# A change to a kernel

A Trainium2 kernel in raw Bass. Each change is traced through the code before it is run; then its result is given, and at the end why.

## The kernel

This version passes the check below. Parts that the changes do not touch are left out, as marked.

~~~python
import numpy as np
import concourse.bass as bass
from concourse import mybir
from concourse.alu_op_type import AluOpType as ALU
ACT = mybir.ActivationFunctionType
AX = mybir.AxisListType
F32 = mybir.dt.float32
F32R = mybir.dt.float32r
BF16 = mybir.dt.bfloat16
I32 = mybir.dt.int32
U32 = mybir.dt.uint32
P = 128
# ... lines 13 to 15 left out
class Region:
    def __init__(self, nc, start, end):
        self.nc, self.at, self.end = nc, start, end
    def place(self, name, shape, dtype):
        size = int(np.prod(shape[1:])) * (2 if dtype == BF16 else 4)
        t = self.nc.alloc_sbuf_tensor_at(name, shape, dtype, offset=self.at)
        self.at += (size + 63) // 64 * 64
        assert self.at <= self.end, (name, self.at, self.end)
        return t
def sweep(eng, base, pairs, body, stages=3, beside=()):
    lag = stages // 2 * 2
    for k in range(lag):
        body(base + k, k % 2, [n <= k for n in range(stages)])
        if k < len(beside):
            beside[k]()
    with eng.Fori(lag // 2, pairs) as j:
        body(base + j * 2, 0, [True] * stages)
        body(base + j * 2 + 1, 1, [True] * stages)
    for k in range(stages - 1):
        body(base + pairs * 2 + k, k % 2, [n > k for n in range(stages)])
def decoder_layer(nc, x, ctx, wq, wk, wv, wo, last_k, last_v, xq, xk, xv, xo, xb,
                  sw1, sb1, sw2, sb2, rw, rb, ew1, eb1, ew2, eb2, out):
    B, L, D = x.shape
    TOK = B * L
    NT = TOK // P
    TB = L // P
    W1, H, DH = last_k.shape
    W = W1 + 1
    DC = D // P
    CK, CD = ctx.shape[1:]
    XA = xq.shape[1]
    XH = 16
    XD = XA // XH
    HP = XA // P
# ... lines 50 to 52 left out
    E, _, FF = ew1.shape
    KF = FF // P
    BLOCKS = (2 * TOK) // P + 2 * E
# ... lines 56 to 63 stand in the diff
    top = nc.sbuf_usable_end
    keep = Region(nc, base, base + 24 * 1024)
    X = keep.place("X", [P, NT, D], F32)
# ... lines 67 to 74 stand in the diff
    zeros = keep.place("zeros", [P, D], F32)
    shared_b1 = keep.place("shared_b1", [P, KF], F32)
    rb_all = keep.place("rb_all", [P, E], F32)
    r1 = keep.at
# ... lines 79 to 82 left out
    PLACES = 3
    WN = 2 * KF * D
# ... lines 85 to 91 stand in the diff
    b1_all = reg.place("b1_all", [P, 2, FF], F32)
    b2_all = reg.place("b2_all", [P, 2, D], F32)
    reg = Region(nc, r2, r3)
# ... lines 95 to 98 left out
    reg = Region(nc, r3, top)
# ... lines 100 to 108 left out
    xn = reg.place("xn", [P, D], F32)
# ... lines 110 to 116 left out
    V = [reg.place(f"V{i}", [P, H, HROW], F32) for i in range(2)]
# ... lines 118 to 126 left out
    reg = Region(nc, r1, r2)
# ... lines 128 to 134 left out
    reg = Region(nc, r3b, top)
    VZ = P + 2 * CK + P
    VB = reg.place("VB", [P, HP, B, VZ], F32)
    reg = Region(nc, r2, r3)
    xv_sb = reg.place("xv_sb", [P, 2, XA], F32)
    w4 = reg.place("w4", [P, 4, DC, D], F32)
    xq_sb = reg.place("xq_sb", [P, DC, XA], F32)
# ... lines 142 to 149 stand in the diff
    xt2l = reg.place("xt2l", [P, DC, P], F32R)
    negm2 = reg.place("negm2", [P, XH], F32)
    den2 = reg.place("den2", [P, 2, XH], F32)
    prob2 = [reg.place(f"prob2_{i}", [P, XH, CK], F32) for i in range(2)]
    pth = reg.place("pth", [P, FC, P], F32R)
    ptl = reg.place("ptl", [P, FC, P], F32R)
    x3t = reg.place("x3t", [P, DC, P], F32)
# ... lines 157 to 163 stand in the diff
    htl = reg.place("htl", [P, KF, GN], F32R)
    xf_sb = reg.place("xf_sb", [P, D], F32)
    fxh = reg.place("fxh", [P, DC, P], F32R)
# ... lines 167 to 193 stand in the diff
        return sems[name]
# ... lines 195 to 199 left out
    passed = sem("passed")
    def pass_waits(eng):
        eng.sem_inc(passed, 1)
    ld = {n: sem("ld_" + n) for n in ("x", "w4", "ctx", "last", "lastv", "xq", "xk", "xv", "xo",
# ... lines 204 to 208 left out
    p_pe, p_act, p_dve = sem("p_pe"), sem("p_act"), sem("p_dve")
    wo_padded = sem("wo_padded")
    ks_hi, ks_lo, ks_dup = sem("ks_hi"), sem("ks_lo"), sem("ks_dup")
    a_names = ("ln", "xn", "xT", "xh", "xl", "qkv", "hi", "lo", "v", "qT", "qE", "qO", "kT",
               "kA", "kD", "pA", "pD", "S", "max", "exp", "tr", "ev0", "ev1", "pv", "rc", "rd", "rT", "rS", "on", "oh",
               "ol", "op", "x1")
    a = {n: sem("a_" + n) for n in a_names}
# ... lines 216 to 225 stand in the diff
    f_x, f_st = sem("f_x"), sem("f_st")
    h_names = ("xT", "xh", "xl", "up", "act", "hh", "hl", "dn", "y")
    h = {n: sem("h_" + n) for n in h_names}
    ld_b, ld_b_pool = sem("ld_b"), sem("ld_b_pool")
    g_y = [sem(f"g_y{t}") for t in range(NT)]
    g_add, g_done = sem("g_add"), sem("g_done")
    credited = [*a.values(), *c.values(), *f.values(), *a_vp, f_st]
    C = CREDIT
    block_ctx = nc.Block()
    block = block_ctx.__enter__()
    CH_WT, CH_WO, CH_CT, CH_KI, CH_WQ, CH_K, CH_V, CH_A, CH_VW = 0, 2, 3, 4, 5, 7, 9, 11, 19
    CHUNKS = 25
    HALF = FL // 2
# ... lines 239 to 242 left out
    def _(sp):
# ... lines 244 to 261 left out
        def prev_values(t, k):
            sp.wait_ge(a["pv"], C + 8 * t - 8)
            pass_waits(sp)
            if k == 0:
                sp.wait_ge(made, 3)
                sp.wait_ge(v_made, 6)
                src = vinit[W:P, :, :]
            else:
                sp.wait_ge(a["v"], C + t)
                src = V[1 - k % 2][W:P, :, :]
            for n in range(2):
                half = vprev[k % 2][n * W:(n + 1) * W, n:H:2, :]
                sp.dma_start(half, src[:, n:H:2, :]).then_inc(a_vp[k % 2], 16)
        with sp.Fori(0, B) as b:
            prev_values(b * TB, 0)
            prev_values(b * TB + 1, 1)
            with sp.Fori(1, TB // 2) as j:
                prev_values(b * TB + j * 2, 2)
# ... lines 280 to 308 stand in the diff
        sp.wait_ge(f["xT"], C + 2)
# ... lines 310 to 320 stand in the diff
        for s in credited:
            pool.sem_inc(s, C)
        steps = 0
        def did(ins):
            nonlocal steps
            steps += 1
            ins.then_inc(made_steps, 1)
# ... lines 328 to 368 left out
        def inverse_deviation(st, s, t):
            pool.wait_ge(s, C + t * 4 + 3)
# ... lines 371 to 386 stand in the diff
            if on[3]:
                pool.wait_ge(c["rd"], C + i - 2)
                pr = prob2[1 - par][:, :, :]
# ... lines 390 to 403 stand in the diff
                pool.tensor_tensor(xt, xt, shared_b2[:, :], ALU.add).then_inc(c["b2"], 1)
            if on[0]:
# ... lines 406 to 453 stand in the diff
    BANKS = ((PQ[0][:, 0, :], 0, 6), (PQ[0][:, 1, :], 6, 12), (PQ[1][:, 0, :], 12, XH))
    cross_x = PQ[1][:, 1, 0:D]
    cross_t = (PQ[2][:, 0, :], PQ[2][:, 1, :], PQ[3][:, 0, :])
    TCH = ((0, 4), (4, 8), (8, FC))
    cross_o = PQ[3][:, 1, 0:D]
    cross_l = PQ[3][:, 1, 512 - E:512]
    cross_x3 = PQ[1][:, 1, D:2 * D]
    up = PQ[0]
# ... lines 462 to 491 left out
    def _(pe):
# ... lines 493 to 507 left out
        ps = begins(CH_WO)
# ... lines 509 to 514 left out
        ps = begins(CH_CT)
# ... lines 516 to 521 left out
        ps = begins(CH_KI)
# ... lines 523 to 536 left out
        for first, w_sb, s in ((CH_K, xk_sb, "xk"), (CH_V, xv_sb, "xv")):
# ... lines 538 to 559 left out
        for n, (b, c0) in enumerate(VW_CH):
            ps = begins(CH_VW + n)
            for ch in range(c0, min(c0 + 4, FC)):
                M = vw_rows(ch)
# ... lines 564 to 574 left out
        def self_attention(i, par, on, starts=0):
# ... lines 576 to 672 left out
        def cross(i, par, on):
# ... lines 674 to 684 left out
            if on[1]:
                pe.wait_ge(c["xn"], C + i)
                pe.wait_ge(c["xl"], C + i - 1)
                pe.wait_ge(c["x3"], C + i - 5)
# ... lines 689 to 691 left out
            if on[4]:
# ... lines 693 to 698 stand in the diff
                        M = vw_rows(n)
# ... lines 700 to 702 left out
            if on[5]:
                pe.wait_ge(c["xn3"], C + i - 4)
# ... lines 705 to 710 left out
            if on[3]:
                pe.wait_ge(c["nrm"], C + i - 2)
                flat = prob2[1 - par][:, :, :].rearrange("p h k -> p (h k)")
                for k, (c0, c1) in enumerate(TCH):
                    pe.wait_ge(c["pl"], C + (i - 4) * 3 + k + 1)
                    for n in range(c0, c1):
                        M = vw_rows(n)
                        last = pe.transpose(cross_t[k][0:M, (n - c0) * P:(n - c0 + 1) * P], flat[:, n * P:n * P + M], ident[:, :])
                    last.then_inc(c["pT"], 1)
            if on[5]:
# ... lines 721 to 729 stand in the diff
            pe.wait_ge(c["x3c"], C + NT)
# ... lines 731 to 772 left out
        def routed_down(e, i):
# ... lines 774 to 776 left out
            for k in range(KF):
                at = DC * FF + k * D
                last = split_product(pe, down_y, (hth[:, k, 0:P], htl[:, k, 0:P]),
                                     [wts[:, place, part, at:at + D] for part in range(2)], k == 0, k == KF - 1)
            last.then_inc(f["dn"], 1)
        def routed_turns(i):
            for n in range(2):
                pe.wait_ge(f["act"], C + i * 2 + n + 1)
# ... lines 785 to 817 stand in the diff
                routed_transposes(i + 1)
                routed_down(e, i - 1)
                routed_turns(i)
            begin = end
        routed_down(E - 1, begin - 1)
# ... lines 823 to 829 left out
    def _(act):
# ... lines 831 to 852 left out
        for first in (CH_K, CH_V):
            for ch in range(2):
                act.wait_ge(p_pe, first + ch + 1)
                for q in range(2):
                    for r in range(2):
                        half = slice(r * XD, (r + 1) * XD)
                        src = PQ[(first + ch) % 4][half, 0, q * B * CK:(q + 1) * B * CK].rearrange("p (b k) -> p b k", b=B)
# ... lines 860 to 865 left out
        for n in range(8):
            b, ch, half = n // 4, n // 2 % 2, n % 2
            act.wait_ge(p_pe, CH_A + n + 1)
            copy(Ah[:, b, ch, half * HALF:(half + 1) * HALF].rearrange("p (a n) -> p a n", a=2),
                 PQ[(CH_A + n) % 4][:, :, 0:HALF // 2]).then_inc(p_act, 1)
# ... lines 871 to 882 stand in the diff
        def self_attention(i, par, on, starts=0):
            keys = self_qkv[:, 0, :].rearrange("p (c n) -> p c n", c=4)
            for u in range(8):
                w = u - 2
                n, is_on, _ = unit(i, par, on, w)
# ... lines 888 to 931 left out
        def cross(i, par, on):
            if on[6]:
                act.wait_ge(c["xn3"], C + i - 5)
                copy(XN3[:, bass.ds(i - 6, 1), :].rearrange("p t d -> p (t d)"), XN3c[:, :]).then_inc(c["x3c"], 1)
            if on[2]:
                act.wait_ge(c["rd"], C + i - 2)
                act.wait_ge(c["pT"], C + (i - 3) * 3)
            for k, (ps, h0, h1) in enumerate(BANKS):
                if on[2]:
                    act.wait_ge(c["max"], C + (i - 2) * 3 + k + 1)
                    for h in range(h0, h1):
                        last = nc.scalar.activation(prob2[par][:, h, :], ps[:, (h - h0) * CK:(h - h0 + 1) * CK], ACT.Exp,
                                                    bias=negm2[:, h:h + 1], accum_out=den2[:, 0, h:h + 1])
                    last.then_inc(c["exp"], 1)
                if on[1] and k == 0:
                    act.wait_ge(c["xT"], C + i)
                    act.wait_ge(c["S"], C + (i - 1) * 3)
                    copy(xt2h[:, :, :], cross_x.rearrange("p (c n) -> p c n", c=DC)).then_inc(c["xh"], 1)
            if on[5]:
                act.wait_ge(c["x3T"], C + i - 4)
                copy(x3t[:, :, :], cross_x3.rearrange("p (c n) -> p c n", c=DC)).then_inc(c["x3"], 1)
            if on[3]:
                act.wait_ge(c["o"], C + i - 3)
                for k, (c0, c1) in enumerate(TCH):
                    act.wait_ge(c["pT"], C + (i - 3) * 3 + k + 1)
                    if k < 2:
                        last = copy(pth[:, c0:c1, :], cross_t[k].rearrange("p (a n) -> p a n", a=4))
                    else:
                        copy(pth[:, c0, :], cross_t[k][:, 0:P])
                        last = copy(pth[0:FLAST, c0 + 1, :], cross_t[k][0:FLAST, P:2 * P])
                    last.then_inc(c["ph"], 1)
# ... lines 963 to 971 left out
        def group_gelu(g):
            for pair, bank in enumerate(pair_banks):
                act.wait_ge(h["up"], 4 * g + pair + 1)
                for k in range(2):
                    half = bank[:, k * GN:(k + 1) * GN]
                    kf = 2 * pair + k
                    nc.scalar.activation(half, half, ACT.Gelu, bias=shared_b1[:, kf:kf + 1]).then_inc(h["act"], 1)
                if pair:
                    group_high(g, pair - 1)
# ... lines 981 to 990 stand in the diff
            act.wait_ge(f["add"], C + i * 2 + n + 1)
            act.wait_ge(f["hT"], C + i * 2)
            nc.scalar.activation(hact[:, n * 512:(n + 1) * 512], up[:, n, :], ACT.Gelu).then_inc(f["act"], 1)
# ... lines 994 to 1004 left out
        total = act.value_load(ends[0:1, E - 1:E], min_val=2 * E, max_val=BLOCKS)
# ... lines 1006 to 1017 left out
    def _(dve):
# ... lines 1019 to 1041 left out
        for first in (CH_K, CH_V):
            for ch in range(2):
                dve.wait_ge(p_pe, first + ch + 1)
                for q in range(2):
                    for r in range(2):
                        half = slice(r * XD, (r + 1) * XD)
                        src = PQ[(first + ch) % 4][half, 1, q * B * CK:(q + 1) * B * CK].rearrange("p (b k) -> p b k", b=B)
# ... lines 1049 to 1054 left out
        for n in range(8):
            b, ch, half = n // 4, n // 2 % 2, n % 2
            cols = slice(half * HALF, (half + 1) * HALF)
            dve.wait_ge(p_act, CH_A + n + 1)
# ... lines 1059 to 1066 stand in the diff
            else:
                less_high(VWl[:, b, c0, :], ps[:, 0, 0:D], VWh[:, b, c0, :])
                last = less_high(VWl[0:FLAST, b, c0 + 1, :], ps[0:FLAST, 0, D:2 * D], VWh[0:FLAST, b, c0 + 1, :])
            last.then_inc(p_dve, 1)
        def layer_norm_steps(o, tile, st, s, free):
            def moments(t):
                pass_waits(dve)
# ... lines 1074 to 1098 left out
        def self_attention(i, par, on, starts=0):
            keys = self_qkv[:, 1, :].rearrange("p (c n) -> p c n", c=4)
            for u in range(8):
# ... lines 1102 to 1116 left out
                    dve.tensor_tensor(o_sb[:, :, :], self_o, o_sb[:, :, :], ALU.mult).then_inc(a["on"], 1)
# ... lines 1118 to 1149 left out
                if on[2] and u == 6:
                    dve.wait_ge(a["op"], C + i - 1)
                    xt = tile_of(i - 2)
                    dve.tensor_tensor(xt, self_m[:, 0:D], xt, ALU.add).then_inc(a["x1"], 1)
                if on[0] and u == 7:
                    dve.wait_ge(a["kT"], C + i + 1)
                    dve.tensor_copy(kst[par][:, 4:8, W:KW], keys).then_inc(a["kD"], 1)
        dve.tensor_copy(before_of(kst[0]), twice(kinit[:, :, :])).then_inc(a_k0, 1)
# ... lines 1158 to 1163 stand in the diff
                    return
                dve.wait_ge(c["ph"], C + (i - 4) * 3 + k + 1)
                c0, c1 = TCH[k]
                if k < 2:
                    last = less_high(ptl[:, c0:c1, :], cross_t[k].rearrange("p (a n) -> p a n", a=4), pth[:, c0:c1, :])
# ... lines 1169 to 1172 left out
            def peak(k):
                if not on[2]:
                    return
                ps, h0, h1 = BANKS[k]
                dve.wait_ge(c["exp"], C + (i - 3) * 3 + k + 1)
# ... lines 1178 to 1193 stand in the diff
            if on[5]:
                dve.wait_ge(c["x3c"], C + i - 5)
                normalized3(i - 5).then_inc(c["xn3"], 1)
            if on[0]:
                moments(i)
                variance(i)
# ... lines 1200 to 1206 stand in the diff
                moments3(t)
                variance3(t)
            if on[2]:
                dve.wait_ge(c["exp"], C + (i - 1) * 3)
                dve.wait_ge(c["nrm"], C + i - 2)
                dve.reciprocal(den2[:, 1, :], den2[:, 0, :]).then_inc(c["rd"], 1)
            if on[0]:
# ... lines 1214 to 1295 stand in the diff
        def group_low(g, pair):
# ... lines 1297 to 1299 left out
        def group_rows(g):
            for m, bank in enumerate(tile_banks):
                t = GT * g + m
                dve.wait_ge(h["dn"], t + 1)
                dve.wait_ge(c["b2"], C + t + 1)
                dve.tensor_tensor(X[:, t, :], bank, X[:, t, :], ALU.add).then_inc(h["y"], 1)
# ... lines 1306 to 1322 stand in the diff
        def routed_rows(e, i):
            dve.wait_ge(f["dn"], C + i + 1)
            dve.wait_ge(f_st, i * 16 + C)
            dve.tensor_tensor(y_sb[:, :], down_y, b2_all[:, e % 2, :], ALU.add).then_inc(f["y"], 1)
        def routed(e, i, rows):
            for n in range(2):
                dve.wait_ge(f["up"], C + i * 2 + n + 1)
                dve.tensor_tensor(up[:, n, :], up[:, n, :], b1_all[:, e % 2, n * 512:(n + 1) * 512], ALU.add).then_inc(f["add"], 1)
# ... lines 1331 to 1395 left out
~~~

## The check

Each version is built for the chip and then run in the instruction-level simulator with its race detector on. The run must end, and the outputs must be finite and agree with the reference within bounds. A version can fail by a data race, a semaphore race, a deadlock, NaN or inf, wrong values, a read of memory that it has not written, or a refusal by the build. The simulator fills memory that was never written with NaN and refuses most reads of bytes that still belong to an earlier tile.

## Change 1, to the kernel above

~~~diff
--- before.py
+++ after.py
@@ -56,8 +56,10 @@
     HROW = 32
     HG = H * HROW // P
     KW = P + W
-    slot_x = nc.dram_tensor("slot_x", [(BLOCKS + 2) * P, D], F32, kind="Internal").ap()
-    slot_y = nc.dram_tensor("slot_y", [BLOCKS * P, D], F32, kind="Internal").ap()
+    CAP = TOK // P
+    SLOTS = E * CAP + 2
+    slot_x = nc.dram_tensor("slot_x", [SLOTS * P, D], F32, kind="Internal").ap()
+    slot_y = nc.dram_tensor("slot_y", [SLOTS * P, D], F32, kind="Internal").ap()
     xf = x.rearrange("b l d -> (b l) d").rearrange("(t p) d -> p t d", p=P)
     of = out.rearrange("b l d -> (b l) d").rearrange("(t p) d -> p t d", p=P)
     base = (nc.sbuf_base + 63) // 64 * 64
@@ -67,8 +69,8 @@
     ident = keep.place("ident", [P, P], F32)
     identb = keep.place("identb", [P, P], BF16)
     window = keep.place("window", [P, 2 * KW], BF16)
-    ones = keep.place("ones", [P, P], F32)
-    before = keep.place("before", [P, P], F32)
+    ones = keep.place("ones", [P, P], BF16)
+    before = keep.place("before", [P, P], BF16)
     rw_sb = keep.place("rw_sb", [P, DC, E], F32)
     minus_half = keep.place("minus_half", [P, 1], F32)
     b_out = keep.place("b_out", [P, D], F32)
@@ -85,7 +87,7 @@
     GT = 2
     GN = GT * P
     GROUPS = NT // GT
-    FRONT = 5
+    FRONT = 4
     reg = Region(nc, r1, r3)
     raw = reg.place("raw", [P, WN], F32)
     wts = reg.place("wts", [P, PLACES, 2, WN], F32R)
@@ -142,8 +144,27 @@
     wo_pad = reg.place("wo_pad", [P, DC, H, HROW], F32)
     reg = Region(nc, r3, top)
     XN3 = reg.place("XN3", [P, NT, D], F32)
+    logits = reg.place("logits", [P, NT, E], F32)
+    best = reg.place("best", [P, NT, 8], F32)
+    dest = reg.place("dest", [P, NT, 2], I32)
+    gate = reg.place("gate", [P, NT, 2], F32)
+    besti = reg.place("besti", [P, 8], U32)
+    bestf = reg.place("bestf", [P, 2], F32)
+    hot = reg.place("hot", [P, 2, E], F32)
+    prod = reg.place("prod", [P, 2, E], F32)
+    slot8 = reg.place("slot8", [P, E], F32)
+    base8 = reg.place("base8", [P, E], F32)
+    iota8 = reg.place("iota8", [P, E], F32)
+    sel = reg.place("sel", [P, E], BF16)
+    cum = [reg.place(f"cum{i}", [P, E], BF16) for i in range(2)]
+    counts = [reg.place(f"counts{i}", [1, E], F32) for i in range(5)]
+    countsi = [reg.place(f"countsi{i}", [1, E], I32) for i in range(2)]
+    ends = reg.place("ends", [1, E], I32)
+    iotab = reg.place("iotab", [1, BLOCKS + 2], F32)
+    later = reg.place("later", [1, BLOCKS + 2, E], F32)
+    tablef = reg.place("tablef", [1, BLOCKS + 2], F32)
+    table = reg.place("table", [1, BLOCKS + 2], I32)
     r3c = reg.at
-    logits = reg.place("logits", [P, NT, E], F32)
     XN3c = reg.place("XN3c", [P, D], F32)
     xn2 = reg.place("xn2", [P, D], F32)
     xt2h = reg.place("xt2h", [P, DC, P], F32R)
@@ -157,7 +178,7 @@
     stats2 = reg.place("stats2", [P, 16], F32)
     stats3 = reg.place("stats3", [P, 16], F32)
     shared_b2 = reg.place("shared_b2", [P, D], F32)
-    reg = Region(nc, r3c + NT * E * 4, top)
+    reg = Region(nc, r3c, top)
     gxh = reg.place("gxh", [P, DC, GN], F32R)
     gxl = reg.place("gxl", [P, DC, GN], F32R)
     hth = reg.place("hth", [P, KF, GN], F32R)
@@ -167,27 +188,16 @@
     fxl = reg.place("fxl", [P, DC, P], F32R)
     hact = reg.place("hact", [P, FF], F32)
     y_sb = reg.place("y_sb", [P, D], F32)
-    e8 = [reg.place(f"e8_{i}", [P, NT, E], F32) for i in range(6)]
-    s16 = [reg.place(f"s16_{i}", [P, NT], F32) for i in range(4)]
-    run = [reg.place(f"run{i}", [P, NT, E], F32) for i in range(3)]
-    best = reg.place("best", [P, NT, 8], F32)
-    besti = reg.place("besti", [P, NT, 8], U32)
-    bestf = reg.place("bestf", [P, NT, 2], F32)
-    gate = reg.place("gate", [P, NT, 2], F32)
-    destf = reg.place("destf", [P, 2, NT], F32)
-    dest = reg.place("dest", [P, 2, NT], I32)
-    iota8 = reg.place("iota8", [P, E], F32)
-    counts = [reg.place(f"counts{i}", [P, E], F32) for i in range(4)]
-    countsi = [reg.place(f"countsi{i}", [P, E], I32) for i in range(2)]
-    ends = reg.place("ends", [1, E], I32)
+    e8 = [reg.place(f"e8_{i}", [P, NT, E], F32) for i in range(2)]
+    p2 = [reg.place(f"p2_{i}", [P, NT, 2], F32) for i in range(2)]
+    s16 = [reg.place(f"s16_{i}", [P, NT], F32) for i in range(3)]
     reg = Region(nc, r1 + 4 * WN + 8 * WN, r3)
     ya = reg.place("ya", [P, NT, D], F32)
     yb = reg.place("yb", [P, NT, D], F32)
     PQ = [nc.alloc_psum_tensor(f"PQ{i}", [P, 2, 512], F32) for i in range(4)]
-    RT_SHIFTED, RT_SEL = 2, 10
-    sel = e8[4][:, :, :]
-    rank_ps, total_ps = PQ[3][:, 1, 0:NT * E], PQ[3][:, 1, NT * E:2 * NT * E]
-    run0 = run[2][:, :, :]
+    GT_SHIFTED = 2
+    RT_COUNTED = 7 * NT - 2
+    rank_ps, total_ps = PQ[3][:, 1, 512 - 2 * E:512 - E], PQ[3][:, 1, 512 - 3 * E:512 - 2 * E]
     sems = {}
     def sem(name):
         sems[name] = nc.alloc_semaphore(name)
@@ -216,10 +226,13 @@
     a_vp = [sem("a_vp0"), sem("a_vp1")]
     a_k0 = sem("a_k0")
     c_names = ("ln", "xn", "xT", "xh", "xl", "S", "max", "exp", "rd", "nrm", "pT", "ph", "pl", "o",
-               "x2", "bo", "ln3", "xn3", "x3c", "x3T", "x3", "lg", "lgc", "wh", "wl", "b2")
+               "x2", "ln3", "xn3", "x3c", "x3T", "x3", "lg", "lgc", "wh", "wl", "b2",
+               "sel", "rk", "dst")
     c = {n: sem("c_" + n) for n in c_names}
     rt, rt_act, rt_pe, rt_idx, rt_done = (sem(n) for n in ("rt", "rt_act", "rt_pe", "rt_idx", "rt_done"))
-    ld_raw, ld_raw_pool, w_split = sem("ld_raw"), sem("ld_raw_pool"), sem("w_split")
+    gt, vw_biased = sem("gt"), sem("vw_biased")
+    ld_raw, ld_raw_w1, ld_raw_w2 = sem("ld_raw"), sem("ld_raw_w1"), sem("ld_raw_w2")
+    w_high, w1_split, w2_split = sem("w_high"), sem("w1_split"), sem("w2_split")
     zeroed, scattered, z_made = sem("zeroed"), sem("scattered"), sem("z_made")
     f_names = ("xT", "xh", "xl", "up", "add", "act", "hT", "hh", "hl", "dn", "y")
     f = {n: sem("f_" + n) for n in f_names}
@@ -280,29 +293,23 @@
                 prev_values(b * TB + j * 2 + 1, 3)
         sp.wait_ge(a["x1"], C + NT)
         sp.dma_start(shared_b2[:, :], sb2.rearrange("(o n) -> o n", o=1).broadcast_to([P, D])).then_inc(ld["biases"], 16)
-        sp.wait_ge(z_made, 1)
         slot_tiles = slot_x.rearrange("(t p) d -> t p d", p=P)
-        with sp.Fori(0, BLOCKS + 2) as t:
-            sp.dma_start(slot_tiles[bass.ds(t, 1)].rearrange("t p d -> p (t d)"), zeros[:, :]).then_inc(zeroed, 16)
         slot_out = slot_y.rearrange("(t p) d -> t p d", p=P)
-        with sp.Fori(2 * NT, BLOCKS) as t:
-            sp.dma_start(slot_out[bass.ds(t, 1)].rearrange("t p d -> p (t d)"), zeros[:, :]).then_inc(zeroed, 16)
-        def raw_weights(e):
-            sp.wait_ge(w_split, 2 * (e + 1))
-            sp.dma_start(raw[:, 0:DC * FF].rearrange("p (c f) -> p c f", c=DC),
-                         ew1[e].rearrange("(c p) f -> p c f", p=P)).then_inc(ld_raw, 16)
-            sp.dma_start(raw[:, DC * FF:].rearrange("p (c n) -> p c n", c=KF),
-                         ew2[e].rearrange("(c p) n -> p c n", p=P)).then_inc(ld_raw, 16)
-        raw_weights(0)
+        sp.wait_ge(c["o"], C + NT)
         for e in range(2):
             sp.dma_start(b1_all[:, e, :], eb1[e].rearrange("(o n) -> o n", o=1).broadcast_to([P, FF])).then_inc(ld_b, 16)
             sp.dma_start(b2_all[:, e, :], eb2[e].rearrange("(o n) -> o n", o=1).broadcast_to([P, D])).then_inc(ld_b, 16)
-        raw_weights(1)
         sp.wait_ge(scattered, 16 * 2 * NT)
         sp.wait_ge(rt_done, 1)
         total = sp.value_load(ends[0:1, E - 1:E], min_val=2 * E, max_val=BLOCKS)
+        def place_of(i):
+            return sp.value_load(table[0:1, bass.ds(i, 1)], min_val=0, max_val=SLOTS - 1)
         def load_block(i):
-            sp.dma_start(xf_sb[:, :], slot_tiles[bass.ds(i, 1)].rearrange("t p d -> p (t d)")).then_inc(f_x, 16)
+            at = place_of(i)
+            sp.dma_start(xf_sb[:, :], slot_tiles[bass.ds(at, 1)].rearrange("t p d -> p (t d)")).then_inc(f_x, 16)
+        def store_block(i):
+            at = place_of(i)
+            sp.dma_start(slot_out[bass.ds(at, 1)].rearrange("t p d -> p (t d)"), y_sb[:, :]).then_inc(f_st, 16)
         load_block(0)
         sp.wait_ge(f["xT"], C + 1)
         load_block(1)
@@ -310,11 +317,11 @@
         load_block(2)
         with sp.Fori(1, total) as i:
             sp.wait_ge(f["xT"], C + i + 2)
-            sp.dma_start(xf_sb[:, :], slot_tiles[bass.ds(i + 2, 1)].rearrange("t p d -> p (t d)")).then_inc(f_x, 16)
+            load_block(i + 2)
             sp.wait_ge(f["y"], C + i)
-            sp.dma_start(slot_out[bass.ds(i - 1, 1)].rearrange("t p d -> p (t d)"), y_sb[:, :]).then_inc(f_st, 16)
+            store_block(i - 1)
         sp.wait_ge(f["y"], C + total)
-        sp.dma_start(slot_out[bass.ds(total - 1, 1)].rearrange("t p d -> p (t d)"), y_sb[:, :]).then_inc(f_st, 16)
+        store_block(total - 1)
         sp.wait_ge(g_done, 16 * NT)
     @block.gpsimd
     def _(pool):
@@ -371,16 +378,26 @@
             pool.tensor_tensor(st[:, 8:9], st[:, 7:8], minus_half[:, :], ALU.pow).then_inc(s, 1)
         with pool.Fori(0, NT) as t:
             inverse_deviation(stats, a["ln"], t)
-        def split_weights(g):
-            if g < 3:
-                pool.wait_ge(ld_raw, 32 * (g + 1))
+        pool.wait_ge(a["x1"], C + NT)
+        pool.iota(iota8[:, :], pattern=[[1, E]], base=0, channel_multiplier=0,
+                  allow_small_or_imprecise_dtypes=True).then_inc(rt_idx, 1)
+        pool.iota(base8[:, :], pattern=[[TOK, E]], base=0, channel_multiplier=0,
+                  allow_small_or_imprecise_dtypes=True).then_inc(rt_idx, 1)
+        pool.iota(iotab[:, :], pattern=[[1, BLOCKS + 2]], base=0, channel_multiplier=0,
+                  allow_small_or_imprecise_dtypes=True).then_inc(rt_idx, 1)
+        def split_half(place, half, highs, done):
+            cols = slice(0, DC * FF) if half == 0 else slice(DC * FF, WN)
+            high, low = wts[:, place, 0, cols], wts[:, place, 1, cols]
+            pool.tensor_copy(high, raw[:, cols]).then_inc(w_high, 1)
+            pool.wait_ge(w_high, highs)
+            pool.tensor_tensor(low, raw[:, cols], high.bitcast(F32), ALU.subtract).then_inc(done, 1)
+        def load_half(e, half):
+            if half == 0:
+                pool.dma_start(raw[:, 0:DC * FF].rearrange("p (c f) -> p c f", c=DC),
+                               ew1[e].rearrange("(c p) f -> p c f", p=P)).then_inc(ld_raw_w1, 16)
             else:
-                pool.wait_ge(ld_raw_pool, 32 * (g - 2))
-            place = 0 if g == 0 else 1 + (g - 1) % 2
-            high, low = wts[:, place, 0, :], wts[:, place, 1, :]
-            pool.tensor_copy(high, raw[:, :]).then_inc(w_split, 1)
-            pool.wait_ge(w_split, 2 * g + 1)
-            pool.tensor_tensor(low, raw[:, :], high.bitcast(F32), ALU.subtract).then_inc(w_split, 1)
+                pool.dma_start(raw[:, DC * FF:].rearrange("p (c n) -> p c n", c=KF),
+                               ew2[e].rearrange("(c p) n -> p c n", p=P)).then_inc(ld_raw_w2, 16)
         pool.wait_ge(a["x1"], C + NT)
         pool.wait_ge(ld_raw, 32)
         def cross(i, par, on):
@@ -390,14 +407,15 @@
                 pool.tensor_tensor(pr, pr, den2[:, 1, :].unsqueeze(2).broadcast_to([P, XH, CK]), ALU.mult).then_inc(c["nrm"], 1)
             if on[1]:
                 t = i - 1
-                pool.wait_ge(c["xn"], C + t + 1)
-                xt = X[:, bass.ds(t, 1), :].rearrange("p t d -> p (t d)")
-                pool.tensor_tensor(xt, xt, b_out[:, :], ALU.add).then_inc(c["bo"], 1)
                 part = bass.ds(t * (WN // NT), WN // NT)
                 high, low = wts[:, 0, 0, part], wts[:, 0, 1, part]
                 pool.tensor_copy(high, raw[:, part]).then_inc(c["wh"], 1)
                 pool.wait_ge(c["wh"], C + t + 1)
                 pool.tensor_tensor(low, raw[:, part], high.bitcast(F32), ALU.subtract).then_inc(c["wl"], 1)
+                if t == NT - 1:
+                    pool.wait_ge(c["wl"], C + NT)
+                    load_half(0, 0)
+                    load_half(0, 1)
             if on[5]:
                 pool.wait_ge(c["xn3"], C + i - 4)
                 xt = X[:, bass.ds(i - 5, 1), :].rearrange("p t d -> p (t d)")
@@ -406,48 +424,47 @@
                 inverse_deviation(stats2, c["ln"], i)
             if on[4]:
                 inverse_deviation(stats3, c["ln3"], i - 4)
+            if on[7]:
+                t = i - 7
+                pool.wait_ge(c["dst"], C + t + 1)
+                pool.wait_ge(c["x3c"], C + t + 1)
+                for k in range(2):
+                    pool.indirect_dma_start(slot_x, bass.IndirectOffsetOnAxis(dest[:, t, k:k + 1], 0),
+                                            XN3[:, t, :], None).then_inc(scattered, 16)
         pool.wait_ge(ld["biases"], 32)
-        sweep(pool, 0, NT // 2, cross, 7)
-        pool.wait_ge(c["wl"], C + NT)
-        pool.sem_inc(w_split, 2)
-        pool.wait_ge(c["x2"], C + NT)
-        pool.iota(iota8[:, :], pattern=[[1, E]], base=0, channel_multiplier=0,
-                  allow_small_or_imprecise_dtypes=True).then_inc(rt_idx, 1)
-        pool.wait_ge(zeroed, 16 * (BLOCKS + 2 + BLOCKS - 2 * NT))
-        pool.wait_ge(c["x3c"], C + NT)
-        pool.wait_ge(rt_done, 1)
-        split_weights(1)
-        for t in range(NT):
-            for k in range(2):
-                pool.indirect_dma_start(slot_x, bass.IndirectOffsetOnAxis(dest[:, k, t:t + 1], 0),
-                                        XN3[:, t, :], None).then_inc(scattered, 16)
-        split_weights(2)
-        def load_weights(e):
-            pool.wait_ge(w_split, 2 * (e + 1))
-            pool.dma_start(raw[:, 0:DC * FF].rearrange("p (c f) -> p c f", c=DC),
-                           ew1[e].rearrange("(c p) f -> p c f", p=P)).then_inc(ld_raw_pool, 16)
-            pool.dma_start(raw[:, DC * FF:].rearrange("p (c n) -> p c n", c=KF),
-                           ew2[e].rearrange("(c p) n -> p c n", p=P)).then_inc(ld_raw_pool, 16)
-        load_weights(2)
-        for e in range(1, E):
-            done = pool.value_load(ends[0:1, e - 1:e], min_val=2, max_val=BLOCKS)
-            pool.wait_ge(f["y"], done + C)
-            pass_waits(pool)
+        pool.wait_ge(zeroed, 16 * 10)
+        pool.wait_ge(rt_idx, 3)
+        for i in range(NT + 7):
+            cross(i, i % 2, [0 <= i - n < NT for n in range(8)])
+        pool.wait_ge(c["o"], C + NT)
+        for e in range(E):
+            place = 1 + e % 2
+            if e >= 2:
+                gone = pool.value_load(ends[0:1, e - 2:e - 1], min_val=2, max_val=BLOCKS)
+                pool.wait_ge(f["up"], gone * 2 + C)
+                pass_waits(pool)
+            pool.wait_ge(ld_raw_w1, 16 * (e + 1))
+            split_half(place, 0, 2 * e + 1, w1_split)
             if e + 1 < E:
-                pool.dma_start(b1_all[:, (e + 1) % 2, :],
-                               eb1[e + 1].rearrange("(o n) -> o n", o=1).broadcast_to([P, FF])).then_inc(ld_b_pool, 16)
-                pool.dma_start(b2_all[:, (e + 1) % 2, :],
-                               eb2[e + 1].rearrange("(o n) -> o n", o=1).broadcast_to([P, D])).then_inc(ld_b_pool, 16)
-                split_weights(e + 2)
-            if e + 2 < E:
-                load_weights(e + 2)
+                pool.wait_ge(w1_split, e + 1)
+                load_half(e + 1, 0)
+            if e >= 2:
+                pool.wait_ge(f["y"], gone + C)
+                pass_waits(pool)
+                pool.dma_start(b1_all[:, e % 2, :], eb1[e].rearrange("(o n) -> o n", o=1).broadcast_to([P, FF])).then_inc(ld_b_pool, 16)
+                pool.dma_start(b2_all[:, e % 2, :], eb2[e].rearrange("(o n) -> o n", o=1).broadcast_to([P, D])).then_inc(ld_b_pool, 16)
+            pool.wait_ge(ld_raw_w2, 16 * (e + 1))
+            split_half(place, 1, 2 * e + 2, w2_split)
+            if e + 1 < E:
+                pool.wait_ge(w2_split, e + 1)
+                load_half(e + 1, 1)
         total = pool.value_load(ends[0:1, E - 1:E], min_val=2 * E, max_val=BLOCKS)
         pool.wait_ge(f_st, total * 16 + C)
         pass_waits(pool)
         for t in range(NT):
             for k, y in enumerate((ya, yb)):
                 pool.indirect_dma_start(y[:, t, :], None, slot_y,
-                                        bass.IndirectOffsetOnAxis(dest[:, k, t:t + 1], 0)).then_inc(g_y[t], 16)
+                                        bass.IndirectOffsetOnAxis(dest[:, t, k:k + 1], 0)).then_inc(g_y[t], 16)
     self_qkv, self_s, self_t = PQ[0], PQ[1], PQ[2]
     self_o = PQ[3][:, 0, :].rearrange("p (g n) -> p g n", g=HG)
     self_m = PQ[3][:, 1, :]
@@ -693,6 +710,7 @@
                 batch = bass.ds((i - 4) // TB, 1)
                 pe.wait_ge(c["x2"], C + i - 4)
                 pe.wait_ge(c["lgc"], C + i - 5)
+                pe.wait_ge(c["dst"], C + i - 6)
                 for k, (c0, c1) in enumerate(TCH):
                     pe.wait_ge(c["pl"], C + (i - 4) * 3 + k + 1)
                     for n in range(c0, c1):
@@ -721,9 +739,18 @@
                 pe.wait_ge(c["x3"], C + i - 4)
                 if on[4]:
                     pe.wait_ge(c["x2"], C + i - 3)
+                pe.wait_ge(c["lgc"], C + i - 5)
+                pe.wait_ge(c["dst"], C + i - 6)
                 for ch in range(DC):
                     last = pe.matmul(cross_l, x3t[:, ch, :], rw_sb[:, ch, :], start=ch == 0, stop=ch == 1)
                 last.then_inc(c["lg"], 1)
+            if on[6]:
+                pe.wait_ge(c["sel"], C + i - 5)
+                pe.wait_ge(c["dst"], C + i - 6)
+                if on[4]:
+                    pe.wait_ge(c["x2"], C + i - 3)
+                pe.matmul(rank_ps, before[:, :], sel[:, :], start=True, stop=False)
+                pe.matmul(rank_ps, ones[:, :], cum[par][:, :], start=False, stop=True).then_inc(c["rk"], 1)
         pe.wait_ge(ld["small"], 48)
         sweep(pe, 0, NT // 2, cross, 7)
         def group_transposes(g):
@@ -785,33 +812,33 @@
                 for k in range(4):
                     last = pe.transpose(down_t[:, n, k * P:(k + 1) * P], hact[:, (4 * n + k) * P:(4 * n + k + 1) * P], ident[:, :])
                 last.then_inc(f["hT"], 1)
-        pe.wait_ge(w_split, 2)
+        pe.wait_ge(c["wl"], C + NT)
         pe.wait_ge(c["x2"], C + NT)
-        pe.wait_ge(c["lgc"], C + NT)
         pe.wait_ge(c["x3c"], C + NT)
         group_transposes(0)
         for g in range(FRONT):
             group_up(g)
+            if g == 0:
+                pe.wait_ge(rt, RT_COUNTED)
+                pe.wait_ge(c["dst"], C + NT)
+                pe.matmul(total_ps, ones[:, :], cum[0][:, :], start=True, stop=True).then_inc(rt_pe, 1)
             if g + 1 < GROUPS:
                 group_transposes(g + 1)
             group_down(g)
-            if g == 0:
-                pe.wait_ge(rt, RT_SEL)
-                pe.matmul(rank_ps, before[:, :], sel.rearrange("p t e -> p (t e)"), start=True, stop=True).then_inc(rt_pe, 1)
-                pe.matmul(total_ps, ones[:, :], sel.rearrange("p t e -> p (t e)"), start=True, stop=True).then_inc(rt_pe, 1)
         pe.wait_ge(rt_done, 1)
         pe.wait_ge(h["y"], GT * FRONT)
         routed_transposes(0)
         begin = 0
         for e in range(E):
             end = pe.value_load(ends[0:1, e:e + 1], min_val=2 * (e + 1), max_val=BLOCKS)
-            pe.wait_ge(w_split, 2 * (e + 2))
+            pe.wait_ge(w1_split, e + 1)
             pe.wait_ge(f["xl"], C + begin + 1)
             routed_up(e)
             routed_transposes(begin + 1)
             if e:
                 routed_down(e - 1, begin - 1)
             routed_turns(begin)
+            pe.wait_ge(w2_split, e + 1)
             with pe.Fori(begin + 1, end) as i:
                 pe.wait_ge(f["xl"], C + i + 1)
                 routed_up(e)
@@ -871,12 +898,18 @@
         for n, (b, c0) in enumerate(VW_CH):
             act.wait_ge(p_pe, CH_VW + n + 1)
             ps = PQ[(CH_VW + n) % 4]
+            if c0 == 0:
+                act.wait_ge(vw_biased, b + 1)
             if c0 + 4 <= FC:
                 last = copy(VWh[:, b, c0:c0 + 4, :].rearrange("p (a c) d -> p a (c d)", a=2), ps[:, :, :])
             else:
                 copy(VWh[:, b, c0, :], ps[:, 0, 0:D])
                 last = copy(VWh[0:FLAST, b, c0 + 1, :], ps[0:FLAST, 0, D:2 * D])
             last.then_inc(p_act, 1)
+        act.wait_ge(z_made, 1)
+        for t in range(0, SLOTS, 13):
+            act.dma_start(slot_x[t * P:(t + 13) * P, :].rearrange("(t p) d -> p t d", p=P),
+                          zeros[:, :].unsqueeze(1).broadcast_to([P, 13, D])).then_inc(zeroed, 16)
         act.wait_ge(p_pe, CHUNKS)
         act.wait_ge(made, 3)
         act.wait_ge(v_made, 6)
@@ -981,10 +1014,12 @@
             group_high(g, 3)
         act.wait_ge(ld["biases"], 32)
         group(0)
-        act.wait_ge(rt, RT_SHIFTED)
-        nc.scalar.activation(e8[1][:, :, :], e8[0][:, :, :], ACT.Exp).then_inc(rt_act, 1)
         for g in range(FRONT):
             group_gelu(g)
+            if g == 0:
+                act.wait_ge(gt, GT_SHIFTED)
+                nc.scalar.activation(e8[1][:, :, :], e8[0][:, :, :], ACT.Exp).then_inc(rt_act, 1)
+                nc.scalar.activation(p2[1][:, :, :], p2[0][:, :, :], ACT.Exp).then_inc(rt_act, 1)
             if g + 1 < GROUPS:
                 group(g + 1)
         def routed_gelu(i, n):
@@ -1059,8 +1094,12 @@
             less_high(Al[:, b, ch, cols].rearrange("p (a n) -> p a n", a=2), PQ[(CH_A + n) % 4][:, :, 0:HALF // 2],
                       Ah[:, b, ch, cols].rearrange("p (a n) -> p a n", a=2)).then_inc(p_dve, 1)
         for n, (b, c0) in enumerate(VW_CH):
+            ps = PQ[(CH_VW + n) % 4]
+            if c0 == 0:
+                dve.wait_ge(ld["small"], 48)
+                dve.wait_ge(p_pe, CH_VW + n + 1)
+                dve.tensor_tensor(ps[0:CK, 0, 0:D], ps[0:CK, 0, 0:D], b_out[0:CK, :], ALU.add).then_inc(vw_biased, 1)
             dve.wait_ge(p_act, CH_VW + n + 1)
-            ps = PQ[(CH_VW + n) % 4]
             if c0 + 4 <= FC:
                 last = less_high(VWl[:, b, c0:c0 + 4, :].rearrange("p (a c) d -> p a (c d)", a=2), ps[:, :, :],
                                  VWh[:, b, c0:c0 + 4, :].rearrange("p (a c) d -> p a (c d)", a=2))
@@ -1158,6 +1197,12 @@
         sweep_self_attention(dve, self_attention)
         dve.wait_ge(a["x1"], C + NT)
         dve.wait_ge(ld["small"], 48)
+        done = 0
+        def route(ins):
+            nonlocal done
+            done += 1
+            ins.then_inc(rt, 1)
+            return done
         def cross(i, par, on):
             def low(k):
                 if not on[4]:
@@ -1178,16 +1223,45 @@
                 dve.wait_ge(c["S"], C + (i - 2) * 3 + k + 1)
                 dve.tensor_reduce(negm2[:, h0:h1], ps[:, 0:(h1 - h0) * CK].rearrange("p (h k) -> p h k", k=CK),
                                   AX.X, ALU.max, negate=True).then_inc(c["max"], 1)
+            if on[7]:
+                dve.wait_ge(c["rk"], C + i - 6)
+                n_slot = route(dve.tensor_tensor(slot8[:, :], rank_ps, base8[:, :], ALU.add))
             if on[6]:
-                dve.wait_ge(c["lg"], C + i - 5)
-                dve.tensor_tensor(logits[:, bass.ds(i - 6, 1), :].rearrange("p t e -> p (t e)"), cross_l, rb_all[:, :],
-                                  ALU.add).then_inc(c["lgc"], 1)
+                t = i - 6
+                dve.wait_ge(c["lg"], C + t + 1)
+                dve.tensor_tensor(logits[:, t, :], cross_l, rb_all[:, :], ALU.add).then_inc(c["lgc"], 1)
             low(0)
+            if on[7]:
+                dve.wait_ge(rt, n_slot)
+                n_prod = route(dve.tensor_tensor(prod[:, :, :], hot[:, :, :], slot8[:, :].unsqueeze(1).broadcast_to([P, 2, E]), ALU.mult))
+            if on[6]:
+                dve.wait_ge(c["lgc"], C + t + 1)
+                n_best = route(dve.max(best[:, t, :], logits[:, t, :]))
             low(1)
+            if on[7]:
+                dve.wait_ge(rt, n_prod)
+                dve.tensor_reduce(dest[:, i - 7, :], prod[:, :, :], AX.X, ALU.add).then_inc(c["dst"], 1)
+            if on[6]:
+                dve.wait_ge(rt, n_best)
+                n_index = route(dve.max_index(besti[:, :], best[:, t, :], logits[:, t, :]))
             peak(0)
+            if on[6]:
+                dve.wait_ge(rt, n_index)
+                n_float = route(dve.tensor_copy(bestf[:, :], besti[:, 0:2]))
             low(2)
+            if on[6]:
+                dve.wait_ge(rt, n_float)
+                n_hot = route(dve.tensor_tensor(hot[:, :, :], iota8[:, :].unsqueeze(1).broadcast_to([P, 2, E]),
+                                                bestf[:, :].unsqueeze(2).broadcast_to([P, 2, E]), ALU.is_equal))
             peak(1)
+            if on[6]:
+                dve.wait_ge(rt, n_hot)
+                dve.tensor_tensor(sel[:, :], hot[:, 0, :], hot[:, 1, :], ALU.add).then_inc(c["sel"], 1)
             peak(2)
+            if on[6]:
+                dve.wait_ge(c["sel"], C + t + 1)
+                counted = route(dve.tensor_tensor(cum[(t + 1) % 2][:, :], cum[t % 2][:, :], sel[:, :], ALU.add))
+                assert t < NT - 1 or counted == RT_COUNTED
             if on[1]:
                 dve.wait_ge(c["xh"], C + i)
                 less_high(xt2l[:, :, :], cross_x.rearrange("p (c n) -> p c n", c=DC), xt2h[:, :, :]).then_inc(c["xl"], 1)
@@ -1200,7 +1274,6 @@
             if on[4]:
                 t = i - 4
                 dve.wait_ge(c["o"], C + t + 1)
-                dve.wait_ge(c["bo"], C + t + 1)
                 xt = tile_of(t)
                 dve.tensor_tensor(xt, cross_o, xt, ALU.add).then_inc(c["x2"], 1)
                 dve.wait_ge(c["x2"], C + t + 1)
@@ -1214,82 +1287,54 @@
                 normalized(i).then_inc(c["xn"], 1)
         moments, variance, normalized = layer_norm_steps(xn2[:, :], tile_of, stats2, c["ln"], c["xT"])
         moments3, variance3, normalized3 = layer_norm_steps(XN3c[:, :], tile_of, stats3, c["ln3"], c["x3T"])
-        sweep(dve, 0, NT // 2, cross, 7)
-        done = 0
-        def route(ins):
-            nonlocal done
-            done += 1
-            ins.then_inc(rt, 1)
-            dve.wait_ge(rt, done)
-        def over_experts(m):
-            return m.unsqueeze(2).broadcast_to([P, NT, E])
-        shifted, expd, hot0, hot1, sel_, dest8 = (m[:, :, :] for m in e8)
-        peak, total, rtotal = (m[:, :] for m in s16[0:3])
-        def choices():
-            dve.wait_ge(c["lgc"], C + NT)
-            dve.wait_ge(c["x3c"], C + NT)
-            route(dve.tensor_reduce(peak, logits[:, :, :], AX.X, ALU.max))
-            route(dve.tensor_tensor(shifted, logits[:, :, :], over_experts(peak), ALU.subtract))
-            assert done == RT_SHIFTED
-            dve.wait_ge(rt_act, 1)
-            route(dve.tensor_reduce(total, expd, AX.X, ALU.add))
-            route(dve.reciprocal(rtotal, total))
-            route(dve.tensor_tensor(shifted, expd, over_experts(rtotal), ALU.mult))
-            for t in range(NT):
-                last = dve.max(best[:, t, :], shifted[:, t, :])
-            route(last)
-            for t in range(NT):
-                last = dve.max_index(besti[:, t, :], best[:, t, :], shifted[:, t, :])
-            route(last)
-            route(dve.tensor_copy(bestf[:, :, :], besti[:, :, 0:2]))
-            dve.wait_ge(rt_idx, 1)
-            every = iota8[:, :].unsqueeze(1).broadcast_to([P, NT, E])
-            dve.tensor_tensor(hot0, every, bestf[:, :, 0:1].broadcast_to([P, NT, E]), ALU.is_equal)
-            route(dve.tensor_tensor(hot1, every, bestf[:, :, 1:2].broadcast_to([P, NT, E]), ALU.is_equal))
-            route(dve.tensor_tensor(sel_, hot0, hot1, ALU.add))
-            assert done == RT_SEL
-        def ranks():
-            dve.wait_ge(rt_pe, 2)
-            tot3 = total_ps.rearrange("p (t e) -> p t e", e=E)
-            dve.tensor_copy(run[0][:, :, :], tot3)
-            dve.tensor_copy(run0, tot3)
-            route(dve.tensor_copy(dest8, rank_ps.rearrange("p (t e) -> p t e", e=E)))
-        end = None
-        def slots_of_pairs():
-            nonlocal end
-            src, span = 0, 1
-            while span < NT:
-                dve.tensor_copy(run[1 - src][:, 0:span, :], run[src][:, 0:span, :])
-                route(dve.tensor_tensor(run[1 - src][:, span:NT, :], run[src][:, span:NT, :], run[src][:, 0:NT - span, :], ALU.add))
-                src, span = 1 - src, span * 2
-            count = run[src][:, NT - 1, :]
-            route(dve.tensor_scalar(counts[0][:, :], count, float(P - 1), None, ALU.add))
-            route(dve.tensor_copy(countsi[0][:, :], counts[0][:, :]))
-            route(dve.tensor_scalar(countsi[1][:, :], countsi[0][:, :], P.bit_length() - 1, None, ALU.arith_shift_right))
-            route(dve.tensor_copy(counts[3][:, :], countsi[1][:, :]))
-            route(dve.tensor_scalar(counts[3][:, :], counts[3][:, :], 2.0, None, ALU.max))
-            route(dve.tensor_copy(counts[0][:, :], counts[3][:, :]))
+        dve.memset(cum[0][:, :], 0.0)
+        dve.wait_ge(rt_idx, 3)
+        for i in range(NT + 7):
+            cross(i, i % 2, [0 <= i - n < NT for n in range(8)])
+        shifted, expd = (m[:, :, :] for m in e8)
+        total, rtotal, gtotal = (m[:, :] for m in s16)
+        first = best[:, :, 0:1]
+        def gates_shifted():
+            dve.tensor_tensor(shifted, logits[:, :, :], first.broadcast_to([P, NT, E]), ALU.subtract).then_inc(gt, 1)
+            dve.tensor_tensor(p2[0][:, :, :], best[:, :, 0:2], first.broadcast_to([P, NT, 2]), ALU.subtract).then_inc(gt, 1)
+        def gates():
+            gated = GT_SHIFTED
+            def step(ins):
+                nonlocal gated
+                gated += 1
+                ins.then_inc(gt, 1)
+                dve.wait_ge(gt, gated)
+            dve.wait_ge(rt_act, 2)
+            step(dve.tensor_reduce(total, expd, AX.X, ALU.add))
+            step(dve.reciprocal(rtotal, total))
+            step(dve.tensor_tensor(gate[:, :, :], p2[1][:, :, :], rtotal.unsqueeze(2).broadcast_to([P, NT, 2]), ALU.mult))
+            step(dve.tensor_tensor(gtotal, gate[:, :, 0], gate[:, :, 1], ALU.add))
+            step(dve.tensor_scalar(gtotal, gtotal, 1e-9, None, ALU.add))
+            step(dve.reciprocal(rtotal, gtotal))
+            step(dve.tensor_tensor(gate[:, :, :], gate[:, :, :], rtotal.unsqueeze(2).broadcast_to([P, NT, 2]), ALU.mult))
+        def blocks_of_experts():
+            def step(ins):
+                dve.wait_ge(rt, route(ins))
+            dve.wait_ge(rt_pe, 1)
+            step(dve.tensor_scalar(counts[0][:, :], total_ps[0:1, :], float(P - 1), None, ALU.add))
+            step(dve.tensor_copy(countsi[0][:, :], counts[0][:, :]))
+            step(dve.tensor_scalar(countsi[1][:, :], countsi[0][:, :], P.bit_length() - 1, None, ALU.arith_shift_right))
+            step(dve.tensor_copy(counts[3][:, :], countsi[1][:, :]))
+            step(dve.tensor_scalar(counts[3][:, :], counts[3][:, :], 2.0, None, ALU.max))
+            dve.tensor_scalar(counts[4][:, :], counts[3][:, :], -1.0, float(CAP), ALU.mult, ALU.add)
+            step(dve.tensor_copy(counts[0][:, :], counts[3][:, :]))
             at, span = 0, 1
             while span < E:
                 dve.tensor_copy(counts[1 - at][:, 0:span], counts[at][:, 0:span])
-                route(dve.tensor_tensor(counts[1 - at][:, span:E], counts[at][:, span:E], counts[at][:, 0:E - span], ALU.add))
+                step(dve.tensor_tensor(counts[1 - at][:, span:E], counts[at][:, span:E], counts[at][:, 0:E - span], ALU.add))
                 at, span = 1 - at, span * 2
-            end, first = counts[at][:, :], counts[2][:, :]
-            route(dve.tensor_tensor(first, end, counts[3][:, :], ALU.subtract))
-            route(dve.tensor_scalar(first, first, float(P), None, ALU.mult))
-            route(dve.tensor_tensor(run0, run[src][:, :, :], run0, ALU.subtract))
-            route(dve.tensor_tensor(dest8, run0, dest8, ALU.add))
-            route(dve.tensor_tensor(dest8, dest8, first.unsqueeze(1).broadcast_to([P, NT, E]), ALU.add))
-            for k, hot in enumerate((hot0, hot1)):
-                route(dve.tensor_tensor(hot, hot, dest8, ALU.mult))
-                route(dve.tensor_reduce(destf[:, k, :], hot, AX.X, ALU.add))
-            route(dve.tensor_copy(dest[:, :, :], destf[:, :, :]))
-            dve.tensor_copy(ends[0:1, :], end[0:1, :]).then_inc(rt_done, 1)
-        def tables():
-            route(dve.tensor_tensor(total, best[:, :, 0], best[:, :, 1], ALU.add))
-            route(dve.tensor_scalar(total, total, 1e-9, None, ALU.add))
-            route(dve.reciprocal(rtotal, total))
-            route(dve.tensor_tensor(gate[:, :, :], best[:, :, 0:2], rtotal.unsqueeze(2).broadcast_to([P, NT, 2]), ALU.mult))
+            end = counts[at][:, :]
+            over = [1, BLOCKS + 2, E]
+            dve.tensor_copy(ends[:, :], end)
+            step(dve.tensor_tensor(later[:, :, :], iotab[:, :].unsqueeze(2).broadcast_to(over), end.unsqueeze(1).broadcast_to(over), ALU.is_ge))
+            step(dve.tensor_tensor(later[:, :, :], later[:, :, :], counts[4][:, :].unsqueeze(1).broadcast_to(over), ALU.mult))
+            step(dve.tensor_reduce(tablef[:, :], later[:, :, :], AX.X, ALU.add))
+            dve.tensor_tensor(table[:, :], tablef[:, :], iotab[:, :], ALU.add).then_inc(rt_done, 1)
         def split_group(g):
             dve.wait_ge(h["xh"], g + 1)
             less_high(gxl[:, :, :].rearrange("p c n -> p (c n)"), group_x, gxh[:, :, :].rearrange("p c n -> p (c n)")).then_inc(h["xl"], 1)
@@ -1306,17 +1351,16 @@
         split_group(0)
         for g in range(FRONT):
             if g == 0:
-                choices()
-            if g == 1:
-                ranks()
-                slots_of_pairs()
+                gates_shifted()
             for pair in range(4):
                 group_low(g, pair)
             if g + 1 < GROUPS:
                 split_group(g + 1)
+            if g == 0:
+                blocks_of_experts()
             group_rows(g)
             if g == 1:
-                tables()
+                gates()
         def routed_split(i):
             dve.wait_ge(f["xh"], C + i + 1)
             less_high(fxl[:, :, :], ffn_x.rearrange("p (c n) -> p c n", c=DC), fxh[:, :, :]).then_inc(f["xl"], 1)
~~~

### Trace

1. The hunks in diff order.
 - slot_x and slot_y become [SLOTS*P, D], with SLOTS = E*CAP+2.
 - ones and before become BF16, and FRONT goes 5→4.
 - Routing buffers move to lie between XN3 and r3c: logits, best, dest, gate, hot, prod, sel, cum, counts, ends, later, table. The e8, p2 and s16 sets shrink.
 - rank_ps and total_ps shrink to E columns each of bank PQ[3][:,1].
 - Semaphores: c gains sel, rk and dst and loses bo; new are gt, vw_biased, ld_raw_w1/w2, w_high, w1_split, w2_split.
 - SP: zeroing and raw_weights go; blocks are addressed through table.
 - Pool: iotas come early, half-splits and half-loads appear, cross is unrolled with stage 7 and its scatter, the expert loop is rewritten.
 - PE: dst/lgc waits, a rank matmul in stage 6, one total matmul, w1_split/w2_split waits.
 - ACT: a vw_biased wait, ten zeroing DMAs, two Exp under gt.
 - DVE: bias into PSUM, routing inside cross, then gates and blocks_of_experts.

2. Sizes. `pool.wait_ge(zeroed, 16 * 10)` must match `range(0, SLOTS, 13)`. Ten trips of 13 tiles cover 130 tiles, so E*CAP = 128, which fits E = 8 and CAP = NT = 16, TOK = 2048, BLOCKS = 48. The last slice is tiles 117 to 129, in bounds. The values of E and TOK are not printed, so this is inferred.

3. Block table. Expert e owns tiles from e*16. Block i maps to i + sum of (CAP - n_e) over experts with i >= end_e. For i = total that gives 128, for total+1 it gives 129 = SLOTS-1. The last `load_block(i + 2)` has i = total-1, so index total+1 <= 49, inside 50 entries. slot_y is no longer zeroed; can a gather read an unwritten row? Destinations lie in each expert's first ceil(count/128) tiles, and every one of those is stored. No such read.

4. RT_COUNTED = 7*16-2 = 110. At i = 21 there have been 16 stage-6 trips of 5 route calls (best, index, float, hot, counted) = 80, and stage 7 ran for i = 7..21, 15 trips of 2 = 30. The total is 110; the assert holds. The last write is cum[(15+1)%2] = cum[0], which PE reads for total_ps.

5. Bank PQ[3][:,1] holds cross_o, cross_l and rank_ps. Can DVE read cross_l while PE writes rank_ps? PE at iteration i issues lg (tile i-5), then rk (tile i-6). DVE reads that cross_l at i+1, but its stage 7 comes first and waits `c["rk"], C + i - 6` with i+1, i.e. C+i-5, the rk just issued. For i+1 = 6 no rk exists yet. PE's next cross_o waits lgc C+i-5 and dst C+i-6, so both earlier reads are over. lg and rk wait x2 at C+i-3 while on[4]. No collision found. Each accumulation group ends before the next begins, so clearing the has_written bits of the bank harms none.

6. WAR on sel and cum. DVE at i waits for rk of tile i-7 before writing sel for tile i-6 and cum[(t+1)%2], last read by that rk. hot is rewritten only after n_prod. cum values reach 16, exact in BF16. The cum[0] memset carries no increment, but later DVE increments stand behind it, and VectorE is strict FIFO. Ordered well enough for PE through sel.

7. Could the cross stages wait in a circle? PE's cross_o at i wants dst C+i-6, which DVE issues in iteration i after low(1). low(1) wants ph, which ACT makes from transposes PE issued at i-1. Pool at i wants dst from DVE iteration i, and DVE needs from pool nrm (stage 3) and the ln steps, which pool issues before its stage 7. No circle.

8. vw_biased: DVE waits p_pe CH_VW+n+1, adds b_out to the CK rows of the first head in the c0 == 0 chunk, and increments; ACT waits b+1 before copying. Softmax rows sum to 1, so the bias enters once, replacing the removed bo add. DVE no longer waits bo and pool no longer writes it. Consistent.

9. Raw loads: load_half(0, ·) follows `pool.wait_ge(c["wl"], C + NT)`, so both readers of raw are over. In the expert loop the w_high values are 2e+1 and 2e+2, matching two copies per expert; each reload waits its own split.

10. Waits removed with the old pool tail: x2, x3c, rt_done, w_split. x3c is now waited per tile in stage 7, and dst replaces rt_done for the scatter indices. But rt_done also covered `ends`. Who orders the new read `gone = pool.value_load(ends[0:1, e - 2:e - 1], ...)` at e = 2? The write is `dve.tensor_copy(ends[:, :], end)` in blocks_of_experts, released by `.then_inc(rt_done, 1)` on the table write.

11. Run pool from the end of cross. `pool.wait_ge(c["o"], C + NT)`: PE's cross counter, before any total matmul. e = 0: ld_raw_w1 16 (own DMA), w_high 1, w1_split 1, ld_raw_w2 16, w_high 2, w2_split 1. e = 1: ld_raw_w1 32, w_high 3, w1_split 2, ld_raw_w2 32, w_high 4, w2_split 2. e = 2: value_load of ends[0]. Every semaphore since c["o"] is raised by pool's own instructions or DMAs. The latest DVE facts pool holds are dst C+NT and its cross companions, all before blocks_of_experts, which waits for rt_pe after group_up(0).

12. Does `f["up"]` help? It is waited after the load and uses the loaded value. SP and PE each wait rt_done before reading ends; this hunk shows the whole pool tail, with no rt_done wait in it. So DVE's write of ends and pool's read are unordered on every schedule. The engines synchronize only through semaphores, as the Trainium skill's architecture overview states, so slow splits do not count as an order. If pool came early it would read bytes no one had written under that name and use a bad threshold; if late, the value is right but the pair is still a race.

13. Remaining places. `dve.tensor_reduce(dest..., ALU.add)` writes I32 directly; the Trainium skill does not say the builder refuses it, and sums up to 16383 are exact in fp32. Space before r3c grows by about 4 KiB for the cross buffers; the total cannot be formed from the printed lines. The group banks for total_ps are in omitted lines.

14. Ranking. The unordered ends read is certain on every schedule. The I32 reduce and the space are only possible and come at build. Reading unwritten bytes depends on timing. The forecast is a data race on ends between DVE and pool.

Verdict before the run: it fails with a data race (chance of passing: 7 in 100).

### Result

The version was refused by the build.

~~~text
ValueError: Not accumulating in float32! This might be a precision bug. Fix or silence `with nc.allow_low_precision(reason=...):`
  line 1437, in kernel: decoder_layer(nc, *args)
  line 1052, in decoder_layer: @block.vector
  line 1293, in _: cross(i, i % 2, [0 <= i - n < NT for n in range(8)])
  line 1243, in cross: dve.tensor_reduce(dest[:, i - 7, :], prod[:, :, :], AX.X, ALU.add).then_inc(c["dst"], 1)
~~~

## Trying a fix

The message names the stage-7 `dve.tensor_reduce(dest[:, i - 7, :], prod[:, :, :], AX.X, ALU.add)`. Its output `dest` is I32, which the builder takes as not accumulating in float32. The change dropped `destf` and the copy that converted it; step 13 noticed the direct write but did not count it as a refusal. A repair needs an F32 sum, then a conversion ordered after it. `gate[:, i - 7, :]` has the right shape and is idle until `gates()`, so no space is added. The extra `route` makes the count at tile NT-1 5*16 + 3*15 = 125, or 8*NT - 3. Other printed reductions write F32. Separately, steps 10 to 12 hold: pool reads `ends` without `rt_done`, so that wait is added before the read.

~~~diff
--- before.py
+++ after.py
@@ -197,5 +197,5 @@
     PQ = [nc.alloc_psum_tensor(f"PQ{i}", [P, 2, 512], F32) for i in range(4)]
     GT_SHIFTED = 2
-    RT_COUNTED = 7 * NT - 2
+    RT_COUNTED = 8 * NT - 3
     rank_ps, total_ps = PQ[3][:, 1, 512 - 2 * E:512 - E], PQ[3][:, 1, 512 - 3 * E:512 - 2 * E]
     sems = {}
@@ -441,4 +441,5 @@
             place = 1 + e % 2
             if e >= 2:
+                pool.wait_ge(rt_done, 1)
                 gone = pool.value_load(ends[0:1, e - 2:e - 1], min_val=2, max_val=BLOCKS)
                 pool.wait_ge(f["up"], gone * 2 + C)
@@ -1241,5 +1242,7 @@
             if on[7]:
                 dve.wait_ge(rt, n_prod)
-                dve.tensor_reduce(dest[:, i - 7, :], prod[:, :, :], AX.X, ALU.add).then_inc(c["dst"], 1)
+                n_dest = route(dve.tensor_reduce(gate[:, i - 7, :], prod[:, :, :], AX.X, ALU.add))
+                dve.wait_ge(rt, n_dest)
+                dve.tensor_copy(dest[:, i - 7, :], gate[:, i - 7, :]).then_inc(c["dst"], 1)
             if on[6]:
                 dve.wait_ge(rt, n_best)
~~~

The reduction now writes F32 and the copy converts exact integers after waiting for it; `dst` still signals the finished indices. `gates()` overwrites `gate` only after the copies are done. The wait count is 125 in both the assert and PE. The `rt_done` wait closes no circle, because DVE reaches it without pool's expert splits. The main risk is a fault that the refusal hid: the enlarged region, the bank shared by `total_ps`, or left-out lines. Chance of passing: 66 in 100.

The patched version passed the check.

The run confirms that the patched version builds and passes in the simulator; it was not run on a chip. The reduction's hunks cure the fault for the check and give up the change's direct write to `dest`, at one more VectorE instruction and wait per tile. "A repair needs an F32 sum" is the chosen cure; the message also offers to silence it. A separate F32 tile was another place. No run tested the `rt_done` wait alone.

## Why change 1 failed

The deciding rule is the builder's, stated in the message: an adding reduction must accumulate in float32 unless the kernel allows low precision. Before the change these lines kept it, because the sum went to an F32 tile and a separate copy converted it. The values are exact either way: the Trainium skill's VectorE page gives fp32 compute, exact for integers below 2^24. The `ends` read falls under another rule: a read on one engine needs a semaphore wait behind the other engine's write.

On a chip. The build refuses this version, so no program exists and nothing reaches a chip.

The trace in hindsight. Step 13 stood on the right line and let it pass. It took the absence of a known rule as leave, although the check's own list names a refusal by the build as a way to fail. The exactness of the sum answered a different question from the builder's.

Step 14 then ranked the race first as certain, though a build refusal precedes any run.

Steps 10 to 12 hold: pool reads `ends` at e = 2 with no wait on `rt_done`. The patched version adds that wait. The race was not seen in a run, because the failing version never got past the build.

Step 1 says that the `p2` set shrinks. The diff adds `p2`; only `e8` and `s16` shrink. Nothing in the result turns on it.

To carry over. When a change gives an adding `tensor_reduce` an output that is not F32, as by merging an F32 reduction with its later conversion, expect the builder's float32 accumulation check to refuse it unless the kernel allows low precision, even where the sum is exact. Rank such a refusal ahead of any race.
